# A change to a kernel

A Trainium2 kernel in raw Bass. Each change is traced through the code before it is run; then its result is given, and at the end why.

## The inputs

From the reference program:

~~~python
kernel_name = 'mk_seq_preln_d2_jaxref_r8_7530a3'
~~~

The reference program's inputs, by name, type and shape:

~~~text
L0_attn_h: float32 [4, 1024, 128]
L0_attn_Wqvk: float32 [128, 384]
L0_attn_Wo: float32 [128, 128]
L0_ffn_router_w: float32 [128, 8]
L0_ffn_gate_proj: float32 [8, 128, 352]
L0_ffn_up_proj: float32 [8, 128, 352]
L0_ffn_down_proj: float32 [8, 352, 128]
L1_attn_w_q: float32 [128, 128]
L1_attn_w_k: float32 [128, 32]
L1_attn_w_v: float32 [128, 32]
L1_attn_w_o: float32 [128, 128]
L1_attn_g: float32 [128]
L1_ffn_W1: float32 [128, 512]
L1_ffn_b1: float32 [512]
L1_ffn_quantum_phases: float32 [512]
L1_ffn_quantum_weights_real: float32 [512]
L1_ffn_quantum_weights_imag: float32 [512]
L1_ffn_W2: float32 [512, 128]
L1_ffn_b2: float32 [128]
~~~

## The kernel

This version passes the check below. Parts that the changes do not touch are left out, as marked.

~~~python
from contextlib import ExitStack
import numpy as np
import concourse.bass as bass
from concourse import mybir
F32 = mybir.dt.float32
BF16 = mybir.dt.bfloat16
ALU = mybir.AluOpType
ACT = mybir.ActivationFunctionType
AX = mybir.AxisListType.X
P = 128
B, S, D = 4, 1024, 128
H, HD, KV = 16, 8, 4
T = B * S // P
GT = 4
NG = T // GT
GW = GT * P
E, F0 = 8, 352
# ... lines 18 to 20 left out
LN_EPS = 1e-5
RMS_EPS = float(np.finfo(np.float32).eps)
# ... lines 23 to 25 left out
SPL = 3
CROSS = SPL * SPL * HD
KROWS = CROSS + SPL
SLOTS = 4
PR = 8
HALF = 512
# ... lines 32 to 36 left out
AT_ONE = 1
class Chain:
    def __init__(self, eng, sem, own_wait=False):
        self.eng, self.sem, self.start, self.n, self.own_wait = eng, sem, 0, 0, own_wait
    def done(self, ins):
        self.n += 1
        ins.then_inc(self.sem, 1)
        self.eng.wait_ge(self.sem, self.start + self.n)
        if self.own_wait:
            self.eng.nop(nofuse=True)
    def loop(self, turn, each):
        self.first = self.start + self.n
        self.start, self.n = self.first + turn * each, 0
    def end_loop(self, turns, each):
        assert self.n == each, (self.n, each)
        self.start, self.n = self.first + turns * each, 0
# ... lines 53 to 94 left out
def build(nc, h_in, Wqvk, Wo0, router_w, gate_proj, up_proj, down_proj, w_q, w_k, w_v, w_o, g_rms,
          W1, b1, phases, w_real, w_imag, W2, b2, rope, out):
    q_parts = [nc.dram_tensor(f"q_parts{l}", (SPL, P, B * S), BF16, kind="Internal").ap() for l in range(2)]
    k_parts = [nc.dram_tensor(f"k_parts{l}", (SPL, r, B * S), BF16, kind="Internal").ap()
# ... lines 99 to 101 left out
    with ExitStack() as ctx:
        def sb(name, shape, dt=F32):
            return ctx.enter_context(nc.sbuf_tensor(name, shape, dt))
# ... lines 105 to 108 left out
        v1 = sb("v1", [P, T, H * (HD + 1)])
        Q = sb("Q", [P, SLOTS, 4, S], BF16)
        K = sb("K", [P, SLOTS, 4, S], BF16)
# ... lines 112 to 120 left out
        hT_all = spare[:, 0:B * S]
        acts = spare[:, B * S:B * S + 6 * GW].rearrange("p (a c n) -> p a c n", a=2, c=len(FCH))
        gated = spare[:, B * S + 6 * GW:B * S + 8 * GW].rearrange("p (a n) -> p a n", a=2)
        act1 = spare[:, B * S:B * S + FC * GW].rearrange("p (c n) -> p c n", c=FC)
        spare_k = K[:, :, :, :].rearrange("p s j n -> p (s j n)").bitcast(F32)
        hid, arg, turns = (spare_k[:, n * FC * GW:(n + 1) * FC * GW].rearrange("p (c n) -> p c n", c=FC)
# ... lines 127 to 132 left out
        wr = sb("wr", [P, E])
        wg = sb("wg", [P, E, F0])
        wu = sb("wu", [P, E, F0])
        wd = sb("wd", [P, len(FCH), E, D])
        wq1 = sb("wq1", [P, D])
        wk1 = sb("wk1", [P, KV * HD])
        wv1 = sb("wv1", [P, KV * HD])
        wo1 = sb("wo1", [P, D])
        gcol = sb("gcol", [P, 1])
        w1 = sb("w1", [P, F1])
        w2 = sb("w2", [P, FC, D])
        b1c = sb("b1c", [P, FC])
        th = sb("th", [P, FC])
        wrl = sb("wrl", [P, FC])
# ... lines 147 to 158 stand in the diff
        rtmp = sb("rtmp", [P, GT])
        power = sb("power", [P, GT])
        tokens = sb("tokens", [P, GT, D])
        tokens2 = sb("tokens2", [P, GT, D])
        hT = sb("hT", [P, GW])
        aT = sb("aT", [P, GW])
        qk32 = probs[:, 0:2, :]
        rest = probs[:, 2:4, :]
        parts = spare[:, B * S:B * S + 2 * SPL * GW].bitcast(BF16)\
            .rearrange("p (two a c n) -> p two a c n", two=2, a=2, c=SPL)
        ew = sb("ew", [P, T, E])
        lower = sb("lower", [P, E, E])
        ra = sb("ra", [P, GT, E])
        rb = sb("rb", [P, GT, E])
        rc = sb("rc", [P, GT, E])
        r1 = sb("r1", [P, GT])
        r2 = sb("r2", [P, GT])
        cmp1 = sb("cmp1", [P, GT, E, E])
        cmp2 = sb("cmp2", [P, GT, E, E])
# ... lines 178 to 186 left out
        ps = ctx.enter_context(nc.psum_tensor("ps", [P, 8, 512], F32))
        def score_a(n):
            return ps[:, 2 * n:2 * n + 2, :].rearrange("p b n -> p (b n)")
        PV_BANK, MISC = 6, 7
        x_in = [sem(f"x_in{b}") for b in range(B)]
        wqvk_in, w_in = sem("wqvk_in"), sem("w_in")
        consts = sem("consts")
        vec, pool_own = sem("vector_own"), sem("gpsimd_own")
        names = ("normed", "turned", "h_ready", "stats", "stats_ready", "rstd_ready", "q_out", "k_out", "v_out",
# ... lines 196 to 202 stand in the diff
            s[l]["parts_written"] = [sem(f"parts_written{l}_{half}") for half in range(2)]
        loaded = [[sem(f"loaded{l}_{k}") for k in range(SLOTS)] for l in range(2)]
        pre = {n: sem("pre_" + n) for n in
               ("attn_staged", "a_turned", "a_ready", "wo_out", "stats", "rstd", "normed", "turned", "h_ready",
                "logits", "shifted", "exped", "weights")}
        moe = {n: sem("moe_" + n) for n in ("gate", "up", "silu", "mul", "down", "acc")}
        ff = {n: sem("ff_" + n) for n in
              ("attn_staged", "a_turned", "a_ready", "wo_out", "added", "stats", "rstd", "normed", "turned", "h_ready",
               "hidden", "arg", "hid", "turns", "reduced", "sine", "mixed", "relu", "y_out", "y_ready", "stored")}
        theta = {n: sem("theta_" + n) for n in ("reduced", "sines", "coef")}
        weights = [
            (wo0[:, :], Wo0), (wr[:, :], router_w),
            (wg[:, :, :], gate_proj.rearrange("e d f -> d e f")), (wu[:, :, :], up_proj.rearrange("e d f -> d e f")),
            *[(wd[0:w, c, :, :], down_proj[:, f:f + w, :].rearrange("e f d -> f e d")) for c, (f, w) in enumerate(FCH)],
            (wq1[:, :], w_q), (wk1[:, :], w_k), (wv1[:, :], w_v), (wo1[:, :], w_o), (gcol[:, :], g_rms),
            (w1[:, :], W1), (w2[:, :, :], W2.rearrange("(c p) d -> p c d", p=P)), (b1c[:, :], b1),
# ... lines 219 to 226 stand in the diff
            eng.nop(nofuse=True)
# ... lines 228 to 251 stand in the diff
                        heads = heads[:, 4 * q:4 * q + 4, :] if l == 0 else heads[:, q:H:KV, :]
                        for r in range(SPL):
                            row = (a * SPL + r) * HD
                            sp.dma_start(Q[row:row + HD, q, :, :], heads).then_inc(loaded[l][q], 16)
                            keys = k_parts[l][r, :, bass.ts(b, S)].rearrange("(h i) n -> i h n", i=HD)
                            keys = keys[:, 4 * q:4 * q + 4, :] if l == 0 else keys[:, q:q + 1, :]
                            sp.dma_start(K[row:row + HD, q, 0:keys.shape[1], :], keys).then_inc(loaded[l][q], 16)
                    w = (HD + 1) * (4 if l == 0 else 1)
                    sp.dma_start(V[:, q, :, 0:w], v1[:, bass.ts(b, 8), w * q:w * q + w]).then_inc(loaded[l][q], 16)
                def negmax_rows(q, g):
                    sp.wait_ge(sl["negmaxT_ready"], g + 1)
                    for c in range(SPL):
# ... lines 264 to 272 stand in the diff
                        g = 4 * b + q
                        if q == 0 or not final:
                            sp.wait_ge(sl["o_turned"], 2 * g + AT_ONE)
                            load(b if q == 0 else b + 1, (q + 3) % 4)
                        if q < 3 or not final:
                            negmax_rows((q + 1) % 4, g + 1)
                with sp.Fori(0, B - 1) as b:
                    batch(b, False)
                batch(B - 1, True)
            with sp.Fori(0, NG) as u:
                sp.wait_ge(ff["y_ready"], u + 1 + AT_ONE)
                sp.dma_start(out_dram[:, bass.ts(u, GT), :], y[:, :, :]).then_inc(ff["stored"], 16)
            sp.wait_ge(ff["stored"], 16 * NG + AT_ONE)
        @block.gpsimd
        def _(pool):
            own = Chain(pool, pool_own, own_wait=True)
            own.done(pool.memset(ident[:, :], 0.0))
            own.done(pool.memset(identb[:, :], 0.0))
# ... lines 291 to 297 stand in the diff
            pool.affine_select(out=causal[:, :], in_=causal[:, :], compare_op=ALU.is_ge, fill=MASKED, base=0,
# ... lines 299 to 305 stand in the diff
                pool.wait_ge(ready, u + 1)
# ... lines 307 to 339 stand in the diff
                own.done(pool.tensor_scalar(turns[:, c, :], arg[:, c, :], 1.0, ROUND, ALU.mult, ALU.add))
                pool.tensor_scalar(turns[:, c, :], turns[:, c, :], -ROUND, 1.0,
                                   ALU.add, ALU.mult).then_inc(ff["turns"], 1)
            def add_b2(u):
                pool.wait_ge(ff["stored"], 16 * u + AT_ONE)
                pool.tensor_tensor(y[:, :, :], x[:, bass.ts(u, GT), :],
                                   b2r[:, :].unsqueeze(1).broadcast_to([P, GT, D]), ALU.add)\
                    .then_inc(ff["added"], 1)
            def feed_forward(u, before=True, now=True, following=True, more=True):
                for c in range(FC):
                    if now:
                        turn_counts(u, c)
                    if c == 2 and more:
                        inverse(ff["stats"], ff["rstd"], u + 2)
                    if c == 1 and before:
                        add_b2(u - 1)
            inverse(ff["stats"], ff["rstd"], 0)
            inverse(ff["stats"], ff["rstd"], 1)
            feed_forward(0, before=False)
            with pool.Fori(0, NG - 3) as v:
                own.loop(v, 1 + FC)
                feed_forward(v + 1)
            own.end_loop(NG - 3, 1 + FC)
            feed_forward(NG - 2, more=False)
            feed_forward(NG - 1, following=False, more=False)
            feed_forward(NG, now=False, following=False, more=False)
        @block.tensor
        def _(pe):
            def turn(src, bank, done):
                for k in range(GT):
                    last = pe.transpose(ps[:, bank, k * P:(k + 1) * P], src[:, k, :], ident[:, :])
                last.then_inc(done, 1)
            def project(l):
# ... lines 373 to 376 left out
                else:
                    wq, wk, wv, rk, wd_v = wq1[:, :], wk1[:, :], wv1[:, :], KV * HD, KV * HD
                read = sl["rest_done"] if l == 0 else sl["qk_sb"]
# ... lines 380 to 382 left out
                def projected(u, half):
                    h, bank = (hT, aT)[half], 4 * half
                    pe.wait_ge(sl["h_ready"], u + 1)
                    if not isinstance(u, int) or u >= 2:
                        pe.wait_ge(read, 2 * u - 2 + AT_ONE)
                        pe.wait_ge(sl["v_taken"], u - 1 + AT_ONE)
                    pe.matmul(ps[:, bank + 1, :], wq, h[:, :], start=True, stop=True).then_inc(sl["q_out"], 1)
                    pe.matmul(ps[0:rk, bank + 2, :], wk, h[:, :], start=True, stop=True).then_inc(sl["k_out"], 1)
                    for k in range(GT):
                        last = pe.matmul(ps[:, bank + 3, k * wd_v:(k + 1) * wd_v], h[:, k * P:(k + 1) * P], wv,
                                         start=True, stop=True)
                    last.then_inc(sl["v_out"], 1)
                turned(0, 0)
                turned(1, 1)
                projected(0, 0)
                with pe.Fori(0, NG // 2 - 1) as v:
                    for half in range(2):
                        turned(2 * v + half + 2, half)
                        projected(2 * v + half + 1, 1 - half)
                projected(NG - 1, 1)
            def attention(l):
                sl, hd = s[l], LAYERS[l]
                G, nB = hd.G, 4 * hd.G
                rows = HD + 1
                def pass_a(quad, slot, j, i):
                    n = 32 * quad + 8 * j + i
                    buf = score_a(i % 2)
                    kj = j if l == 0 else 0
                    if not isinstance(n, int) or n >= 2:
                        pe.wait_ge(sl["max_done"], n - 1)
                    w = hd.keys(i)
                    for c in range(0, w, 512):
                        e = min(c + 512, w)
                        diag = hd.causal and e == w
                        last = pe.matmul(buf[:, c:e], Q[0:CROSS, slot, j, i * P:(i + 1) * P],
                                         K[0:CROSS, slot, kj, c:e], start=True, stop=not diag)
                        if diag:
                            last = pe.matmul(buf[:, w - P:w], identb[:, :], causal[:, :],
                                             start=False, stop=True)
                    last.then_inc(sl["scores"], 1)
                def pass_b(g, q, m, j):
# ... lines 424 to 429 left out
                    last = pe.matmul(ps[:, 4 + j % 2, c:HALF], K[0:KROWS, q, kj, t * P:(t + 1) * P],
                                     Q[0:KROWS, q, j, h * HALF + c:(h + 1) * HALF], start=True, stop=not diag)
                    if diag:
                        last = pe.matmul(ps[:, 4 + j % 2, c:c + P], causal[:, :], identb[:, :],
                                         start=False, stop=True)
                    last.then_inc(sl["scoresT"], 1)
                def pv(g, q, m):
                    h, t = hd.groups[m]
                    c = hd.cols(m)
                    if t == 0:
                        pe.wait_ge(sl["o_copied"], 2 * g + h + AT_ONE)
                    for j in range(4):
# ... lines 442 to 444 left out
                        last = pe.matmul(ps[32 * j:32 * j + rows, PV_BANK, c:HALF],
# ... lines 446 to 448 left out
                    last.then_inc(sl["pv_done"], 1)
                def negmax_turn(g, g_prev_norms):
                    pe.wait_ge(sl["negmax_ready"], g + 1)
                    pe.wait_ge(sl["attn_done"], g_prev_norms + AT_ONE)
# ... lines 453 to 455 left out
                def out_turn(g, h, turned_max):
                    pe.wait_ge(sl["o_copied"], 2 * g + h + 1 + AT_ONE)
                    pe.wait_ge(sl["attn_done"], 2 * g + h + AT_ONE)
                    pe.wait_ge(sl["negmaxT_ready"], turned_max)
                    for k in range(4):
                        last = pe.transpose(ps[:, MISC, k * P:(k + 1) * P], oT[:, k * P:(k + 1) * P], ident[:, :])
                    last.then_inc(sl["o_turned"], 1)
# ... lines 463 to 496 left out
            def prepare(u, stage):
                if stage == 0:
                    pe.wait_ge(pre["attn_staged"], u + 1)
                    pe.wait_ge(pre["h_ready"], u)
                    turn(tokens, 6, pre["a_turned"])
                elif stage == 1:
                    pe.wait_ge(pre["a_ready"], u + 1)
                    pe.wait_ge(pre["weights"], u)
                    for k in range(GT):
                        last = pe.matmul(ps[:, 7, k * D:(k + 1) * D], aT[:, k * P:(k + 1) * P], wo0[:, :],
                                         start=True, stop=True)
                    last.then_inc(pre["wo_out"], 1)
                elif stage == 2:
                    pe.wait_ge(pre["normed"], u + 1)
                    turn(tokens2, 6, pre["turned"])
                else:
                    pe.wait_ge(pre["h_ready"], u + 1)
                    for k in range(GT):
                        last = pe.matmul(ps[:, 7, k * E:(k + 1) * E], hT[:, k * P:(k + 1) * P], wr[:, :],
                                         start=True, stop=True)
                    last.then_inc(pre["logits"], 1)
            def gate_up(u, e):
                for c, (f, w) in enumerate(FCH):
# ... lines 520 to 522 left out
                    pe.wait_ge(moe["silu"], n + 1)
                    pe.matmul(ps[0:w, par, :], wg[:, e, f:f + w], moving,
                              start=True, stop=True).then_inc(moe["gate"], 1)
                    pe.wait_ge(moe["mul"], n + 1)
                    pe.matmul(ps[0:w, 2 + par, :], wu[:, e, f:f + w], moving,
                              start=True, stop=True).then_inc(moe["up"], 1)
            def down(u, e):
                n = E * u + e
                pe.wait_ge(moe["mul"], 3 * n + 5)
                pe.wait_ge(moe["acc"], n + 1)
                for k in range(GT):
                    for c, (f, w) in enumerate(FCH):
                        last = pe.matmul(ps[:, 4 + e % 2, k * D:(k + 1) * D],
                                         acts[0:w, e % 2, c, k * P:(k + 1) * P], wd[0:w, c, e, :],
                                         start=(c == 0), stop=(c == len(FCH) - 1))
                last.then_inc(moe["down"], 1)
# ... lines 539 to 546 left out
            def ff_prepare(u, stage):
# ... lines 548 to 550 left out
                elif stage == 1:
                    pe.wait_ge(ff["a_ready"], u + 1)
                    for k in range(GT):
                        pe.matmul(ps[:, 1, k * D:(k + 1) * D], aT[:, k * P:(k + 1) * P], wo1[:, :],
                                  start=True, stop=False)
                        last = pe.matmul(ps[:, 1, k * D:(k + 1) * D], aT[:, k * P:(k + 1) * P], ident[:, :],
                                         start=False, stop=True)
                    last.then_inc(ff["wo_out"], 1)
# ... lines 559 to 568 left out
            def ff_out(u, c):
                pe.wait_ge(ff["relu"], FC * u + c + 1)
                if c == 0:
                    pe.wait_ge(ff["y_ready"], u + AT_ONE)
                for k in range(GT):
                    last = pe.matmul(ps[:, 6, k * D:(k + 1) * D], act1[:, c, k * P:(k + 1) * P], w2[:, c, :],
                                     start=(c == 0 and k == 0), stop=(c == FC - 1), skip_group_check=True)
                last.then_inc(ff["y_out"], 1)
# ... lines 577 to 597 left out
            pe.wait_ge(consts, 5)
# ... lines 599 to 614 left out
            with pe.Fori(0, NG - 3) as v:
                feed_forward(v + 1)
            feed_forward(NG - 2, more=False)
            feed_forward(NG - 1, following=False, more=False)
            feed_forward(NG, now=False, following=False, more=False)
        @block.scalar
        def _(act):
# ... lines 622 to 624 left out
            act.sem_inc(moe["silu"], 2)
            for l in range(2):
                act.sem_inc(s[l]["exp_done"], 2)
            def project(l):
                sl = s[l]
                nh = H if l == 0 else KV
                rows = (P, P if l == 0 else KV * HD)
                def input_of(u, half):
                    h = (hT, aT)[half]
                    act.wait_ge(sl["turned"], u + 1)
                    if not isinstance(u, int) or u >= 2:
                        act.wait_ge(sl["v_out"], u - 1)
                    if l == 0:
                        act.activation(h[:, :], ps[:, 4 * half, :], ACT.Copy).then_inc(sl["h_ready"], 1)
                    else:
                        act.activation(h[:, :], ps[:, 4 * half, :], ACT.Copy, scale=gcol[:, 0:1])\
# ... lines 641 to 647 stand in the diff
                            act.wait_ge(sl[("q_out", "k_out")[n]], u + 1)
                            src = ps[0:r, 4 * half + 1 + n, :]
                        else:
                            act.wait_ge(sl["qk_sb"], 2 * u + n + 1 + AT_ONE)
                            src = qk32[0:r, n, :]
                        act.activation(parts[0:r, half, n, 0, :], src, ACT.Copy).then_inc(sl["hi_done"], 1)
                    if more:
                        input_of(u + 2, half)
                    act.wait_ge(sl["v_out"], u + 1)
                    act.activation(v1[:, bass.ts(u, GT), 0:nh * (HD + 1)]
                                   .rearrange("p t (h i) -> p t h i", i=HD + 1)[:, :, :, 0:HD],
                                   ps[:, 4 * half + 3, 0:GT * nh * HD].rearrange("p (t h i) -> p t h i", t=GT, i=HD),
                                   ACT.Copy).then_inc(sl["v_taken"], 1)
                    for n in range(2):
                        r = rows[n]
                        act.wait_ge(sl["rest_done"], 2 * u + n + 1 + AT_ONE)
                        act.activation(parts[0:r, half, n, 1, :], rest[0:r, n, :], ACT.Copy)\
# ... lines 665 to 673 stand in the diff
                sl, hd = s[l], LAYERS[l]
                G, nB = hd.G, 4 * hd.G
                def negmax_copy(g):
                    act.wait_ge(sl["negmaxT_psum"], g + 1)
                    if not isinstance(g, int) or g > 0:
                        act.wait_ge(sl["negmax_rows"], 16 * SPL * g)
# ... lines 680 to 682 left out
                def batch(b, final):
                    for q in range(4):
                        g = 4 * b + q
                        for ev in hd.events:
                            if ev[0] == "B":
# ... lines 688 to 695 left out
                            elif ev[0] == "OC":
                                act.wait_ge(sl["pv_done"], G * g + hd.last_of_half[ev[1]] + 3)
                                act.activation(oT[:, :], ps[:, PV_BANK, :], ACT.Copy)\
                                    .then_inc(sl["o_copied"], 1)
                            elif ev[0] == "MC" and not (final and q == 3):
                                negmax_copy(g + 1)
                with act.Fori(0, B - 1) as b:
                    batch(b, False)
                batch(B - 1, True)
            def prepare(u, stage):
                if stage == 0:
                    act.wait_ge(pre["a_turned"], u + 1)
                    act.activation(aT[:, :], ps[:, 6, :], ACT.Copy).then_inc(pre["a_ready"], 1)
                elif stage == 2:
                    act.wait_ge(pre["turned"], u + 1)
                    act.wait_ge(pre["logits"], u)
                    act.activation(hT[:, :], ps[:, 6, :], ACT.Copy)
                    act.activation(hT_all[:, bass.ts(u, GW)], ps[:, 6, :], ACT.Copy).then_inc(pre["h_ready"], 1)
                elif stage == 3:
                    act.wait_ge(pre["shifted"], u + 1)
                    act.activation(rb[:, :, :], ra[:, :, :], ACT.Exp).then_inc(pre["exped"], 1)
            def experts(u, more):
                for e in range(E):
                    for c, (f, w) in enumerate(FCH):
                        n = 3 * (E * u + e) + c
                        par = (3 * e + c) % 2
                        act.wait_ge(moe["gate"], n + 1)
                        act.wait_ge(moe["mul"], n + 1)
                        act.activation(gated[0:w, par, :], ps[0:w, par, :], ACT.Silu).then_inc(moe["silu"], 1)
                    if more and e in (1, 5, 7):
                        prepare(u + 1, e // 2)
            act.wait_ge(consts, 5)
# ... lines 728 to 739 left out
            def ff_prepare(u, stage):
                if stage == 0:
                    act.wait_ge(ff["a_turned"], u + 1 + AT_ONE)
                    act.activation(aT[:, :], ps[:, 0, :], ACT.Copy).then_inc(ff["a_ready"], 1)
                else:
                    act.wait_ge(ff["turned"], u + 1)
                    act.activation(hT_all[:, bass.ts(u, GW)], ps[:, 7, :], ACT.Copy).then_inc(ff["h_ready"], 1)
# ... lines 747 to 787 left out
        def _(dve):
            own = Chain(dve, vec)
            dve.sem_inc(moe["mul"], 2)
            dve.sem_inc(moe["acc"], 2)
            for l in range(2):
                dve.sem_inc(s[l]["pv_done"], 2)
            def reduce_angle(dst, src):
                own.done(dve.tensor_scalar(tc1[:, :], src, 1.0 / TWO_PI, ROUND, ALU.mult, ALU.add))
                own.done(dve.tensor_scalar(tc1[:, :], tc1[:, :], ROUND, None, ALU.subtract))
                own.done(dve.scalar_tensor_tensor(tc2[:, :], tc1[:, :], -C1, src, ALU.mult, ALU.add))
                own.done(dve.scalar_tensor_tensor(tc2[:, :], tc1[:, :], -C2, tc2[:, :], ALU.mult, ALU.add))
                own.done(dve.tensor_scalar(dst, tc2[:, :], PI_IN, -PI_IN, ALU.min, ALU.max))
            def phases_terms():
                dve.wait_ge(w_in, 16 * len(weights))
                reduce_angle(thr[:, :], th[:, :])
                own.done(dve.tensor_scalar(thc[:, :], thr[:, :], float(np.pi / 2), None, ALU.add))
                own.done(dve.scalar_tensor_tensor(argb[:, :], b1c[:, :], 0.1, thr[:, :], ALU.mult, ALU.add))
                own.done(dve.tensor_scalar(argb[:, :], argb[:, :], 1.0 / TWO_PI, None, ALU.mult))
# ... lines 806 to 808 left out
                own.done(dve.tensor_tensor(cos_th[:, :], cos_th[:, :], wrl[:, :], ALU.mult))
                own.done(dve.tensor_tensor(sin_th[:, :], sin_th[:, :], wim[:, :], ALU.mult))
                own.done(dve.tensor_tensor(cos_th[:, :], cos_th[:, :], sin_th[:, :], ALU.add))
                own.done(dve.scalar_tensor_tensor(coef[:, :], cos_th[:, :], 0.1, wim[:, :], ALU.mult, ALU.mult))
            def statistics(u, ready):
                apart(dve)
                for k in range(GT):
                    last = dve.bn_stats(stats[:, k, :], x[:, u * GT + k, :])
                own.done(last)
                apart(dve)
                for k in range(GT):
                    last = dve.bn_aggr(mv[:, k, :], stats[:, k, :])
                last.then_inc(ready, 1)
            def normalise(u, rstd_ready, dst, done):
                dve.wait_ge(rstd_ready, u + 1)
                for k in range(GT):
                    last = dve.tensor_scalar(dst[:, k, :], x[:, u * GT + k, :], mv[:, k, 0:1], rstd[:, k:k + 1],
                                             ALU.subtract, ALU.mult)
                last.then_inc(done, 1)
# ... lines 828 to 846 stand in the diff
                        last = dve.tensor_scalar(tokens[:, k, :], x[:, u * GT + k, :], mv_all[:, u * GT + k, 0:1],
                                                 rstd_all[:, bass.ds(u * GT + k, 1)], ALU.subtract, ALU.mult)
                    last.then_inc(sl["normed"], 1)
                def body(u, half, more):
                    src = [ps[0:rows[n], 4 * half + 1 + n, :] for n in range(2)]
                    if l == 1:
                        for n, out_sem in enumerate(("q_out", "k_out")):
                            dve.wait_ge(sl[out_sem], u + 1)
                            dve.wait_ge(sl["rest_done"], 2 * u + AT_ONE)
                            dve.tensor_tensor(qk32[0:rows[n], n, :], src[n], ropeT[0:rows[n], half * GW:(half + 1) * GW],
                                              ALU.mult).then_inc(sl["qk_sb"], 1)
                            src[n] = qk32[0:rows[n], n, :]
                        if more:
                            norm(u + 2)
                    dve.wait_ge(sl["split_done"], 2 * u + AT_ONE)
                    for n in range(2):
                        dve.wait_ge(sl["hi_done"], 2 * u + n + 1)
                        dve.tensor_tensor(rest[0:rows[n], n, :], src[n], parts[0:rows[n], half, n, 0, :], ALU.subtract)\
                            .then_inc(sl["rest_done"], 1)
                    if l == 0 and more:
                        norm(u + 2)
                    for n in range(2):
# ... lines 869 to 877 stand in the diff
                for half in range(2):
                    body(NG - 2 + half, half, False)
            def attention(l):
                sl, hd = s[l], LAYERS[l]
                def row_max(quad, j, i, par):
# ... lines 883 to 886 left out
                def negmax_split(g, par):
                    dve.wait_ge(sl["max_done"], 32 * g + 32)
                    if not isinstance(g, int) or g > 0:
                        dve.wait_ge(sl["negmaxT_psum"], g)
                    mx = rowmax[:, par, :]
                    own.done(dve.tensor_scalar(negmax[:, 0, :], mx, -1.0, None, ALU.mult))
                    own.done(dve.scalar_tensor_tensor(negrest[:, :], mx, -1.0, negmax[:, 0, :],
                                                      ALU.mult, ALU.subtract))
# ... lines 895 to 897 left out
                def normalise_out(g, b, q, h):
                    dve.wait_ge(sl["o_turned"], 2 * g + h + 1 + AT_ONE)
                    o = ps[:, MISC, :].rearrange("p (k j c) -> p k j c", k=4, c=32)
                    own.done(dve.reciprocal(rden[:, :, :], o[:, :, :, HD]))
                    dst = attn[:, bass.ds(8 * b + 4 * h, 4), :]
                    dst = dst.rearrange("p k (a c i) -> p k a c i", a=4, c=4)
                    dst = dst[:, :, q, :, :] if l == 0 else dst[:, :, :, q, :]
                    dve.tensor_tensor(dst, o[:, :, :, 0:HD], rden[:, :, :].unsqueeze(3).broadcast_to([P, 4, 4, HD]),
                                      ALU.mult).then_inc(sl["attn_done"], 1)
# ... lines 907 to 932 left out
            def prepare(u, stage):
                if stage == 0:
                    dve.tensor_copy(tokens[:, :, :], attn[:, bass.ts(u, GT), :]).then_inc(pre["attn_staged"], 1)
                elif stage == 1:
                    dve.wait_ge(pre["wo_out"], u + 1)
# ... lines 938 to 940 left out
                    dve.wait_ge(pre["stats"], u + 1)
                    normalise(u, pre["rstd"], tokens2, pre["normed"])
                elif stage == 3:
                    dve.wait_ge(pre["logits"], u + 1)
# ... lines 945 to 948 left out
                    dve.tensor_tensor(ra[:, :, :], lg, over_e(r1[:, :]), ALU.subtract).then_inc(pre["shifted"], 1)
                    dve.wait_ge(pre["exped"], u + 1)
# ... lines 951 to 953 left out
                    mine = rb[:, :, :].unsqueeze(3).broadcast_to([P, GT, E, E])
                    other = rb[:, :, :].unsqueeze(2).broadcast_to([P, GT, E, E])
                    dve.tensor_tensor(cmp1[:, :, :, :], other, mine, ALU.is_gt)
                    own.done(dve.tensor_tensor(cmp2[:, :, :, :], other, mine, ALU.is_equal))
                    own.done(dve.tensor_tensor(cmp2[:, :, :, :], cmp2[:, :, :, :],
                                               lower[:, :, :].unsqueeze(1).broadcast_to([P, GT, E, E]), ALU.mult))
                    own.done(dve.tensor_tensor(cmp1[:, :, :, :], cmp1[:, :, :, :], cmp2[:, :, :, :], ALU.add))
                    own.done(dve.tensor_reduce(ra[:, :, :], cmp1[:, :, :, :], AX, ALU.add))
                    own.done(dve.scalar_tensor_tensor(rc[:, :, :], ra[:, :, :], 2.0, rb[:, :, :],
                                                      ALU.is_lt, ALU.mult))
                    own.done(dve.tensor_reduce(r1[:, :], rc[:, :, :], AX, ALU.add))
                    own.done(dve.reciprocal(r2[:, :], r1[:, :]))
                    dve.tensor_tensor(ew[:, bass.ts(u, GT), :], rc[:, :, :], over_e(r2[:, :]), ALU.mult)\
                        .then_inc(pre["weights"], 1)
            def multiply(u, e):
                for c, (f, w) in enumerate(FCH):
                    n = 3 * (E * u + e) + c
                    par = (3 * e + c) % 2
                    if c == 0 and e:
                        dve.wait_ge(moe["down"], E * u + e - 1 + AT_ONE)
                    dve.wait_ge(moe["silu"], n + 3)
                    dve.wait_ge(moe["up"], n + 1)
                    dve.tensor_tensor(acts[0:w, e % 2, c, :], ps[0:w, 2 + par, :], gated[0:w, par, :], ALU.mult)\
                        .then_inc(moe["mul"], 1)
            def accumulate(u, e):
                n = E * u + e
                dve.wait_ge(moe["down"], n + 1 + AT_ONE)
                dve.wait_ge(moe["acc"], n + 2)
                if e == 0:
                    dve.wait_ge(pre["weights"], u + 1)
                for k in range(GT):
                    xs = x[:, u * GT + k, :]
# ... lines 986 to 991 stand in the diff
                    if e:
                        accumulate(u, e - 1)
                    if more and e in (0, 3):
                        prepare(u + 1, e // 2)
# ... lines 996 to 1008 stand in the diff
            own.end_loop(NG - 1, chain)
            experts(NG - 1, False)
            dve.wait_ge(moe["acc"], E * NG + 2)
            project(1)
            attention(1)
            dve.wait_ge(s[1]["attn_done"], 2 * NQ + AT_ONE)
            def ff_prepare(u, stage):
                if stage == 0:
                    dve.wait_ge(ff["a_turned"], u + AT_ONE)
                    dve.tensor_copy(tokens[:, :, :], attn[:, bass.ts(u, GT), :]).then_inc(ff["attn_staged"], 1)
                elif stage == 1:
                    xs = x[:, bass.ts(u, GT), :]
                    dve.wait_ge(ff["wo_out"], u + 1)
                    own.done(dve.tensor_tensor(xs, xs, ps[:, 1, :].rearrange("p (t d) -> p t d", t=GT), ALU.add))
                    statistics(u, ff["stats"])
                else:
                    dve.wait_ge(ff["stats"], u + 1)
                    if not isinstance(u, int) or u > 0:
                        dve.wait_ge(ff["turned"], u)
                    normalise(u, ff["rstd"], tokens2, ff["normed"])
# ... lines 1029 to 1032 left out
            def mixed(u, c):
                dve.wait_ge(ff["sine"], FC * u + c + 1)
                a = arg[:, c, :]
                dve.scalar_tensor_tensor(a, a, coef[:, c:c + 1], hid[:, c, :], ALU.mult, ALU.add)\
                    .then_inc(ff["mixed"], 1)
            def finish(u):
                dve.wait_ge(ff["y_out"], FC * u + 2 * FC)
                dve.wait_ge(ff["added"], u + 1)
                dve.tensor_tensor(y[:, :, :], y[:, :, :], ps[:, 6, :].rearrange("p (t d) -> p t d", t=GT),
                                  ALU.add).then_inc(ff["y_ready"], 1)
# ... lines 1043 to 1078 left out
    return np.ascontiguousarray(np.tile(factor.T, (H, 1)), dtype=np.float32)
# ... lines 1080 to 1095 left out
~~~

## The check

Each version is built for the chip and then run in the instruction-level simulator with its race detector on. The run must end, and the outputs must be finite and agree with the reference within bounds. A version can fail by a data race, a semaphore race, a deadlock, NaN or inf, wrong values, a read of memory that it has not written, or a refusal by the build. The simulator fills memory that was never written with NaN and refuses most reads of bytes that still belong to an earlier tile.

## Change 1, to the kernel above

~~~diff
--- before.py
+++ after.py
@@ -147,12 +147,15 @@
         wim = sb("wim", [P, FC])
         b2r = sb("b2r", [P, D])
         ropeT = sb("ropeT", [P, S])
-        stats_all = sb("stats_all", [P, T, 6])
+        BT = T // B
+        stats_b = sb("stats_b", [P, BT, 6])
         mv_all = sb("mv_all", [P, T, 2])
         rstd_all = sb("rstd_all", [P, T])
-        rtmp_all = sb("rtmp_all", [P, T])
-        rms_all = sb("rms_all", [P, T])
-        power_all = sb("power_all", [P, T])
+        rtmp_b = sb("rtmp_b", [P, T])
+        power_b = sb("power_b", [P, T // B])
+        mv1 = sb("mv1", [P, GT, 2])
+        rms = sb("rms", [P, GT])
+        rtmp1 = sb("rtmp1", [P, GT])
         stats = sb("stats", [P, GT, 6])
         mv = sb("mv", [P, GT, 2])
         rstd = sb("rstd", [P, GT])
@@ -196,7 +199,7 @@
                  "qk_sb", "v_taken", "hi_done", "rest_done", "mid_done", "split_done", "scores", "max_done", "negmax_ready", "negmaxT_psum",
                  "negmaxT_ready", "negmax_rows", "scoresT", "exp_done", "pv_done", "o_copied", "o_turned",
                  "attn_done")
-        from_one = ("qk_sb", "v_taken", "rest_done", "split_done", "o_copied", "o_turned",
+        from_one = ("rstd_ready", "qk_sb", "v_taken", "rest_done", "split_done", "o_copied", "o_turned",
                     "attn_done")
         s = [{n: sem(f"{n}{l}") for n in names} for l in range(2)]
         for l in range(2):
@@ -219,8 +222,7 @@
             (th[:, :], phases), (wrl[:, :], w_real), (wim[:, :], w_imag),
             (b2r[:, :], b2.rearrange("(a d) -> a d", a=1).broadcast_to([P, D])), (ropeT[:, :], rope),
         ]
-        starting = [s[l][n] for l in range(2) for n in from_one] + [n for l in range(2) for n in s[l]["parts_written"]] + \
-            [moe["down"]] + \
+        starting = [s[l][n] for l in range(2) for n in from_one] + [moe["down"]] + \
             [ff[n] for n in ("arg", "y_ready", "a_turned", "stored")]
         block = ctx.enter_context(nc.Block())
         def apart(eng):
@@ -228,24 +230,13 @@
         @block.sync
         def _(sp):
             for b in range(B):
-                tiles = slice(b * (T // B), (b + 1) * (T // B))
+                tiles = slice(b * BT, (b + 1) * BT)
                 sp.dma_start(x[:, tiles, :], x_dram[:, tiles, :]).then_inc(x_in[b], 16)
             for semaphore in starting:
                 sp.sem_inc(semaphore, 1)
             sp.sem_inc(ff["y_out"], FC)
             for l in range(2):
                 sl = s[l]
-                rows_k = P if l == 0 else KV * HD
-                with sp.Fori(0, NG // 2) as v:
-                    for half in range(2):
-                        u = 2 * v + half
-                        sp.wait_ge(sl["split_done"], 2 * u + 2 + AT_ONE)
-                        sp.dma_start(q_parts[l][:, :, bass.ts(u, GW)].rearrange("c p n -> p c n"),
-                                     parts[:, half, 0, :, :]).then_inc(sl["parts_written"][half], 16)
-                        sp.dma_start(k_parts[l][:, :, bass.ts(u, GW)].rearrange("c p n -> p c n"),
-                                     parts[0:rows_k, half, 1, :, :]).then_inc(sl["parts_written"][half], 16)
-                for half in range(2):
-                    sp.wait_ge(sl["parts_written"][half], 32 * (NG // 2) + AT_ONE)
                 def load(b, q):
                     for a in range(SPL):
                         heads = q_parts[l][a, :, bass.ts(b, S)].rearrange("(h i) n -> i h n", i=HD)
@@ -264,9 +255,15 @@
                         sp.dma_start(Q[CROSS + c:CROSS + c + 1, q, :, :].rearrange("c j (i n) -> c (j i) n", n=P),
                                      negmaxT[32 * c:32 * c + 32, :]).then_inc(sl["negmax_rows"], 16)
                 sp.wait_ge(consts, 6)
+                sp.wait_ge(sl["v_taken"], 2 + AT_ONE)
+                for half in range(2):
+                    sp.wait_ge(sl["parts_written"][half], 32)
+                for q in range(2):
+                    load(0, q)
                 sp.wait_ge(sl["v_taken"], NG + AT_ONE)
-                for q in range(3):
-                    load(0, q)
+                for half in range(2):
+                    sp.wait_ge(sl["parts_written"][half], 32 * (NG // 2))
+                load(0, 2)
                 negmax_rows(0, 0)
                 def batch(b, final):
                     for q in range(4):
@@ -291,7 +288,7 @@
             own.done(pool.memset(causal[:, :], 0.0))
             own.done(pool.memset(lower[:, :, :], 0.0))
             own.done(pool.memset(power[:, :], -0.5))
-            own.done(pool.memset(power_all[:, :], -0.5))
+            own.done(pool.memset(power_b[:, :], -0.5))
             for m in (ident, identb):
                 pool.affine_select(out=m[:, :], in_=m[:, :], compare_op=ALU.not_equal, fill=1.0, base=0,
                                    pattern=[[-1, P]], channel_multiplier=1).then_inc(consts, 1)
@@ -299,7 +296,7 @@
                                pattern=[[-1, P]], channel_multiplier=1).then_inc(consts, 1)
             pool.affine_select(out=lower[:, :, :], in_=lower[:, :, :], compare_op=ALU.is_ge, fill=1.0, base=0,
                                pattern=[[-1, E], [1, E]], channel_multiplier=0).then_inc(consts, 1)
-            pool.memset(v1[:, :, :], 1.0).then_inc(consts, 1)
+            pool.memset(v1[:, :, HD::HD + 1], 1.0).then_inc(consts, 1)
             pool.wait_ge(consts, 5)
             apart(pool)
             def inverse(ready, done, u):
@@ -307,33 +304,51 @@
                 apart(pool)
                 own.done(pool.tensor_scalar(rtmp[:, :], mv[:, :, 1], LN_EPS, 1.0, ALU.add, ALU.mult))
                 pool.tensor_tensor(rstd[:, :], rtmp[:, :], power[:, :], ALU.pow).then_inc(done, 1)
-            def inverse_all(l):
-                pool.wait_ge(s[l]["stats_ready"], 1)
+            def inverse_of_batches():
+                for b in range(B):
+                    pool.wait_ge(s[0]["stats_ready"], b + 1)
+                    apart(pool)
+                    tiles = slice(b * BT, (b + 1) * BT)
+                    own.done(pool.tensor_scalar(rtmp_b[:, tiles], mv_all[:, tiles, 1], LN_EPS, 1.0, ALU.add, ALU.mult))
+                    own.done(pool.tensor_tensor(rstd_all[:, tiles], rtmp_b[:, tiles], power_b[:, :], ALU.pow))
+                    pool.sem_inc(s[0]["rstd_ready"], 1)
+            def inverse_rms(u):
+                pool.wait_ge(s[1]["stats_ready"], u + 1)
                 apart(pool)
-                var = mv_all[:, :, 1]
-                own.done(pool.tensor_scalar(rtmp_all[:, :], var, LN_EPS, 1.0, ALU.add, ALU.mult))
-                if l == 0:
-                    pool.tensor_tensor(rstd_all[:, :], rtmp_all[:, :], power_all[:, :], ALU.pow)\
-                        .then_inc(s[l]["rstd_ready"], 1)
-                    return
-                own.done(pool.tensor_tensor(rms_all[:, :], rtmp_all[:, :], power_all[:, :], ALU.pow))
-                own.done(pool.tensor_tensor(rtmp_all[:, :], var, rms_all[:, :], ALU.mult))
-                own.done(pool.tensor_tensor(rtmp_all[:, :], rtmp_all[:, :], rms_all[:, :], ALU.mult))
-                own.done(pool.tensor_scalar(rtmp_all[:, :], rtmp_all[:, :], RMS_EPS, 1.0, ALU.add, ALU.mult))
-                own.done(pool.tensor_tensor(rtmp_all[:, :], rtmp_all[:, :], power_all[:, :], ALU.pow))
-                pool.tensor_tensor(rstd_all[:, :], rms_all[:, :], rtmp_all[:, :], ALU.mult)\
-                    .then_inc(s[l]["rstd_ready"], 1)
-            inverse_all(0)
-            pool.wait_ge(s[0]["rstd_ready"], 1)
-            apart(pool)
-            pool.memset(K[64:96, :, :, :], 1.0).then_inc(consts, 1)
+                var = mv1[:, :, 1]
+                own.done(pool.tensor_scalar(rtmp1[:, :], var, LN_EPS, 1.0, ALU.add, ALU.mult))
+                own.done(pool.tensor_tensor(rms[:, :], rtmp1[:, :], power[:, :], ALU.pow))
+                own.done(pool.tensor_tensor(rtmp1[:, :], var, rms[:, :], ALU.mult))
+                own.done(pool.tensor_tensor(rtmp1[:, :], rtmp1[:, :], rms[:, :], ALU.mult))
+                own.done(pool.tensor_scalar(rtmp1[:, :], rtmp1[:, :], RMS_EPS, 1.0, ALU.add, ALU.mult))
+                own.done(pool.tensor_tensor(rtmp1[:, :], rtmp1[:, :], power[:, :], ALU.pow))
+                own.done(pool.tensor_tensor(rstd_all[:, bass.ts(u, GT)], rms[:, :], rtmp1[:, :], ALU.mult))
+                pool.sem_inc(s[1]["rstd_ready"], 1)
+            def write_parts(l):
+                sl = s[l]
+                rows_k = P if l == 0 else KV * HD
+                with pool.Fori(0, NG // 2) as v:
+                    for half in range(2):
+                        u = 2 * v + half
+                        pool.wait_ge(sl["split_done"], 2 * u + 2 + AT_ONE)
+                        pool.dma_start(q_parts[l][:, :, bass.ts(u, GW)].rearrange("c p n -> p c n"),
+                                       parts[:, half, 0, :, :]).then_inc(sl["parts_written"][half], 16)
+                        pool.dma_start(k_parts[l][:, :, bass.ts(u, GW)].rearrange("c p n -> p c n"),
+                                       parts[0:rows_k, half, 1, :, :]).then_inc(sl["parts_written"][half], 16)
+            own.done(pool.memset(K[64:96, 0:2, :, :], 1.0))
+            inverse_of_batches()
+            pool.memset(K[64:96, 2:4, :, :], 1.0).then_inc(consts, 1)
             pool.wait_ge(consts, 6)
             apart(pool)
-            with pool.Fori(0, NG) as u:
-                own.loop(u, 1)
-                inverse(pre["stats"], pre["rstd"], u)
-            own.end_loop(NG, 1)
-            inverse_all(1)
+            write_parts(0)
+            inverse(pre["stats"], pre["rstd"], 0)
+            with pool.Fori(0, NG - 1) as u:
+                own.loop(u, 8)
+                inverse(pre["stats"], pre["rstd"], u + 1)
+                inverse_rms(u)
+            own.end_loop(NG - 1, 8)
+            inverse_rms(NG - 1)
+            write_parts(1)
             def turn_counts(u, c):
                 pool.wait_ge(ff["arg"], FC * u + c + 1 + AT_ONE)
                 apart(pool)
@@ -641,7 +656,8 @@
                             .then_inc(sl["h_ready"], 1)
                 def body(v, half, more):
                     u = 2 * v + half
-                    act.wait_ge(sl["parts_written"][half], 32 * v + AT_ONE)
+                    if not isinstance(v, int) or v > 0:
+                        act.wait_ge(sl["parts_written"][half], 32 * v)
                     for n in range(2):
                         r = rows[n]
                         if l == 0:
@@ -665,9 +681,11 @@
                             .then_inc(sl["mid_done"], 1)
                 for half in range(2):
                     input_of(half, half)
-                with act.Fori(0, NG // 2 - 1) as v:
+                for half in range(2):
+                    body(0, half, True)
+                with act.Fori(0, NG // 2 - 2) as v:
                     for half in range(2):
-                        body(v, half, True)
+                        body(v + 1, half, True)
                 for half in range(2):
                     body(NG // 2 - 1, half, False)
             def attention(l):
@@ -828,19 +846,22 @@
             def project(l):
                 sl = s[l]
                 rows = (P, P if l == 0 else KV * HD)
-                for b in range(B):
-                    if l == 0:
-                        dve.wait_ge(x_in[b], 16)
-                        apart(dve)
-                    with dve.Fori(0, T // B) as t:
-                        dve.bn_stats(stats_all[:, t + b * (T // B), :], x[:, t + b * (T // B), :])\
-                            .then_inc(sl["stats"], 1)
-                dve.wait_ge(sl["stats"], T)
-                apart(dve)
-                for t in range(T):
-                    last = dve.bn_aggr(mv_all[:, t, :], stats_all[:, t, :])
-                last.then_inc(sl["stats_ready"], 1)
+                def statistics_of_batch(b):
+                    dve.wait_ge(x_in[b], 16)
+                    apart(dve)
+                    for k in range(BT):
+                        last = dve.bn_stats(stats_b[:, k, :], x[:, b * BT + k, :])
+                    own.done(last)
+                    apart(dve)
+                    for k in range(BT):
+                        last = dve.bn_aggr(mv_all[:, b * BT + k, :], stats_b[:, k, :])
+                    own.done(last)
+                    dve.sem_inc(sl["stats_ready"], 1)
                 def norm(u):
+                    if l == 1:
+                        dve.wait_ge(sl["rstd_ready"], u + 1 + AT_ONE)
+                    elif isinstance(u, int) and u < 2:
+                        dve.wait_ge(sl["rstd_ready"], 1 + AT_ONE)
                     if not isinstance(u, int) or u > 0:
                         dve.wait_ge(sl["turned"], u)
                     for k in range(GT):
@@ -869,9 +890,14 @@
                         dve.wait_ge(sl["mid_done"], 2 * u + n + 1)
                         dve.tensor_tensor(parts[0:rows[n], half, n, 2, :], rest[0:rows[n], n, :],
                                           parts[0:rows[n], half, n, 1, :], ALU.subtract).then_inc(sl["split_done"], 1)
-                dve.wait_ge(sl["rstd_ready"], 1)
+                if l == 0:
+                    statistics_of_batch(0)
                 norm(0)
                 norm(1)
+                if l == 0:
+                    for b in range(1, B):
+                        statistics_of_batch(b)
+                    dve.wait_ge(sl["rstd_ready"], B + AT_ONE)
                 with dve.Fori(0, NG // 2 - 1) as v:
                     for half in range(2):
                         body(2 * v + half, half, True)
@@ -986,6 +1012,18 @@
                     last = dve.scalar_tensor_tensor(xs, ps[:, 4 + e % 2, k * D:(k + 1) * D],
                                                     ew[:, u * GT + k, e:e + 1], xs, ALU.mult, ALU.add)
                 last.then_inc(moe["acc"], 1)
+            def statistics_rms(u):
+                dve.wait_ge(s[1]["rstd_ready"], u + AT_ONE)
+                dve.wait_ge(moe["acc"], E * u + E + 2)
+                apart(dve)
+                for k in range(GT):
+                    last = dve.bn_stats(stats[:, k, :], x[:, u * GT + k, :])
+                own.done(last)
+                apart(dve)
+                for k in range(GT):
+                    last = dve.bn_aggr(mv1[:, k, :], stats[:, k, :])
+                own.done(last)
+                dve.tensor_copy(mv_all[:, bass.ts(u, GT), :], mv1[:, :, :]).then_inc(s[1]["stats_ready"], 1)
             def experts(u, more):
                 for e in range(E):
                     multiply(u, e)
@@ -996,13 +1034,14 @@
                 accumulate(u, E - 1)
                 if more:
                     prepare(u + 1, 3)
+                statistics_rms(u)
             project(0)
             phases_terms()
             attention(0)
             dve.wait_ge(s[0]["attn_done"], 2 * NQ + AT_ONE)
             for stage in range(4):
                 prepare(0, stage)
-            chain = 2 + 11
+            chain = 2 + 11 + 2
             with dve.Fori(0, NG - 1) as u:
                 own.loop(u, chain)
                 experts(u, True)
~~~

### Trace

1. The diff, in order.
 - Buffers: `stats_all`, `rtmp_all`, `rms_all`, `power_all` go. `stats_b` [P,8,6], `rtmp_b` [P,32], `power_b` [P,8], `mv1`, `rms`, `rtmp1` come.
 - `rstd_ready` joins `from_one`; `parts_written` leaves `starting`.
 - SP: part writes leave; two loads come early, the third later.
 - Pool: `power_b` memset, strided `v1` memset, `K` memset in two halves, `inverse_of_batches`, `inverse_rms`, `write_parts`, a loop of 8 chain steps.
 - Scalar: `body(0, half)` is peeled and `parts_written` waits lose AT_ONE.
 - Vector `project`: per-batch statistics and new waits in `norm`.
 - Vector MoE: `statistics_rms` is added and `chain` becomes 15.

2. Constants: T = 32, BT = 8, GT = 4, NG = 8, GW = 512. Removed bytes per partition are 768+128+128+128 = 1152. Added are 192+128+32+32+16+16 = 416. Space shrinks.

3. Do the ones columns of `v1` survive? `v1[:, :, HD::HD + 1]` names columns 8, 17, ..., 143. The `v1` activation writes `[:, :, :, 0:HD]` for 16 heads in layer 0, so all 144 columns exist. Layer 1 rewrites four heads in columns 0..35 and keeps 8, 17, 26, 35, and its loads take exactly those 36. The memset still brings `consts` to 5.

4. K rows 72..74 must hold 1. `own.done(pool.memset(K[64:96, 0:2, :, :], 1.0))` completes before pool goes on. The slot 2:4 memset raises `consts` to 6, and SP has `sp.wait_ge(consts, 6)` before its first load. Both halves are therefore complete.

5. Layer 0 statistics. Vector runs `statistics_of_batch(0)`; the `own.done(last)` after `bn_aggr` precedes `dve.sem_inc(sl["stats_ready"], 1)`. Pool waits 1, computes tiles 0..7, waits for its own write, and increments `rstd_ready`. `norm(0)` and `norm(1)` read tiles 0..3 and 4..7 after `wait_ge(..., 2)`.
 Can 2 be met without the SP start increment? Pool's second increment needs `stats_ready` at 2, which Vector issues only after `norm(1)`. So 2 means SP plus batch 0. The later wait for 5 needs all five increments and precedes the loop that reads tiles 8..31 without a wait.

6. Overlap inside `mv_all`: Vector writes tiles 16..23 while pool reads 8..15, which are different bytes. `stats_b` is rewritten only after the previous `bn_aggr` completed through `own.done`. `rtmp_b` is sliced per batch. The `pow` operands are all [P,8] in SBUF, legal for GpSimd. `power_b` is memset with a completed own step.

7. Can `norm(1)` hang? It waits `turned` at 1, which TensorE gives after `normed`; the identities came with `consts` 5, before pool's statistics work. Batches 1..3 depend only on `x_in`. No cycle arises.

8. `write_parts`: for u = 0 pool waits `split_done` at 3, for u = 7 at 17. Vector increments twice per u, and its own `wait_ge(split_done, 2 * u + AT_ONE)` at u = 0 orders the SP increment first. `mid_done` and `hi_done` put Scalar's writes ahead of that. Both DMAs follow the wait on the pool queue.

9. `parts` reuse. Half 0 at v = 1 waits 32, v = 2 waits 64, v = 3 waits 96. The Scalar loop has 2 trips, giving bodies 1 and 2; bodies 0 and 3 are static. The Trainium skill's DMA page warns that completion increments of transfers sharing a semaphore can mix before either has landed. Can v = 1 transfers help reach 32? They need `split_done` of u = 2 or 3, hence Scalar's hi copy, hence Scalar's wait at 32 in that half. They cannot be in flight before 32 is complete. SP's waits at 32 and 128 are exact for the same reason.

10. Early loads. `load(0, 0)` and `load(0, 1)` read DRAM columns 0..1023, written by u = 0 and 1, under `parts_written` 32 in both halves. V comes from tiles 0..7, under `v_taken` 3; SP issued the start increment itself, so that count needs both Scalar writes. Concurrent writes go to columns from 1024 and tiles from 8.

11. Could `spare` share bytes with Q? Its definition is left out. Its used length is 4096 + 4096 fp32 = 32 KiB, and Q is also 32 KiB. If they coincided, `parts` would occupy bytes 16384..28671, while Q slots 0 and 1 end at 16383. Only slot 2 would meet `parts`, and `load(0, 2)` waits for 128 on both halves, after every DMA read. `hT_all` would meet slots 0 and 1, but its MoE readers finish before `project(1)` through `dve.wait_ge(moe["acc"], E * NG + 2)`. Either layout holds.

12. First `parts` write of layer 1 has no `parts_written` wait. Ordering against MoE use comes through that same `acc` wait, then `normed`, `turned`, `h_ready`, `q_out` and `qk_sb`. Layer 0's part reads had been waited for by SP before attention 0 could load slot 2.

13. `statistics_rms(u)`. It waits `moe["acc"]` at 8u + 10: start 2 plus 8(u+1), so x is final. The `rstd_ready` wait is u + 1: at u = 0 only SP's increment can exist, at u = 3 SP plus three, at u = 7 eight. Pool then has finished reading `mv1`. `stats` is shared with `prepare`, but `dve.wait_ge(pre["stats"], u + 1)` closes that reader first. `tensor_copy` reads `mv1` after `own.done`, and its completion raises `stats_ready`.

14. Pool order in MoE: `inverse(0)`, then per trip `inverse(u+1)` and `inverse_rms(u)`. Vector in trip u does `prepare(u+1)` first and `statistics_rms(u)` last. They match; the last `inverse_rms(7)` pairs with `experts(7, False)`. `write_parts(0)` ends after projection and blocks nothing in attention.

15. Chain counts. Pool: 1 in `inverse` plus 7 in `inverse_rms` = 8, equal to `own.loop(u, 8)`. Vector: the former 13 plus two `own.done` = 15. The assertion in `end_loop` holds.

16. Layer 1 `norm(u)` waits u + 2, at u = 7 nine = SP plus eight. That covers `rstd_all` and, through `stats_ready`, the `mv_all` copy. Pool's rewriting of `rstd_all` follows layer 0's reads through `pre["stats"]`. Removed waits were `stats` at T and `rstd_ready` at 1; steps 5 and 13 replace them. The RMS formula is unchanged, only by groups of four tiles.

17. The riskiest access is the early load of slots 0 and 1 during projection, closed by `sp.wait_ge(sl["parts_written"][half], 32)` with `sp.wait_ge(sl["v_taken"], 2 + AT_ONE)`. No fault was found on the printed lines. The remaining doubt is in left-out lines and aliases. The forecast is a pass.

Verdict before the run: it passes the check (chance of passing: 86 in 100).

### Result

The version failed with a data race.

~~~text
PsumBankConflict: PSUM bank conflict (core 0): PE WRITE(ps) and the earlier Activation READ(ps) both use PSUM bank 2, partitions 0-31, and nothing orders them: the earlier instruction is Activation instruction #61 and engine PE is only synchronized with Activation instructions through #57.
Prior Instruction I-9696 : ACT Activation wait:S[k_out0]>=7 out=[dt.bfloat16@Q_set+9728:[[16384, 128], [1, 512]]] in=[dt.float32@ps_set+1024:[[4096, 128], [1, 512]], 0, 1, 0] func=ActivationFunctionType.Copy  update:S[hi_done0]++1
Current Instruction I-1251 :  PE Matmult out=[dt.float32@ps_set+1024:[[4096, 128], [1, 256]]] in=[dt.bfloat16@K_set:[[16384, 72], [1, 256]], dt.bfloat16@Q_set+128:[[16384, 72], [1, 128]]] start_tensor_calc=True stop_tensor_calc=False tile_size=(128, 128) tile_position=(0, 0) 
~~~

## Trying a fix

The PE Matmult reads Q at offset 128: layer 0, slot 0, `i` = 1, so `score_a(1)` and bank 2. The Activation, #61, waits `k_out0` at 7: the hi copy of u = 6, half 0, bank 2. `n` = 1 brings no `max_done` wait in `pass_a`. PE's last projection, u = 7, waits for `rest_done` 13 and `v_taken` 7, so only readers through u = 5 are covered. Slot 0 likely gated the rest: it used to load after `v_taken` at `NG + AT_ONE` and all parts. The change loads it after `v_taken` 3 and `parts_written` 32. PE must see the last readers of banks 0 to 7 finish. The end of `project` serves both layers; `read` means `rest_done` or `qk_sb`. Delaying the loads would undo the change.

~~~diff
--- before.py
+++ after.py
@@ -416,4 +416,6 @@
                         projected(2 * v + half + 1, 1 - half)
                 projected(NG - 1, 1)
+                pe.wait_ge(read, 2 * NG + AT_ONE)
+                pe.wait_ge(sl["v_taken"], NG + AT_ONE)
             def attention(l):
                 sl, hd = s[l], LAYERS[l]
~~~

The counts are 17 for `read` and 9 for `v_taken`: one start increment plus all 16 or 8 reads. In layer 0 each `rest_done` follows its `hi_done`, so both readers of banks 1, 2, 5 and 6 are covered; `v_taken` covers the rest. Neither count needs an attention instruction, so no cycle arises, and no space is added. The early loads stay. The remaining risk is a second race that the first hid, likely around left-out attention lines or buffers. Chance of passing: 85 in 100.

The patched version passed the check.

The run confirms that the two waits close the bank conflict and cause no deadlock; the patched version was not run on a chip. The patch cures the fault and keeps the early loads. It orders slightly more than the rule asks: the first scores use banks 0 to 3, yet also wait for the readers of banks 4 to 7. "Slot 0 likely gated the rest" guesses at left-out PE lines. Layer 1's pair was not tested alone.

## Why change 1 failed

The deciding rule is that two engines on one PSUM bank and quadrant must be ordered, whichever bytes each wants next. It comes from the message and from the Trainium skill's PSUM page. Before the change the first score matmuls were protected by way of the slot load (inferred, since PE's wait for that load is among the left-out lines), which came after every part had been written and so after every hi copy. A chip is exposed too: overlap raises `PSUM_COLLISION` and corrupts reads, and an early matmul would overwrite the key projection.

The trace in hindsight. Step 10 stopped short. It took the early `load(0, 0)` and `load(0, 1)` and checked DRAM columns and V tiles; step 11 added SBUF overlap. Neither asked what the loads release on PE: score matmuls into PSUM banks that projection still uses. Step 16's list of removed waits missed the second meaning of `parts_written` at its full count, which also proved that the hi copies had left PSUM. Step 17 picked the right place, the early load, but closed it with waits that cover only the loaded data.

The printed code shows it: `score_a` uses banks 0 to 3, projection uses `4 * half + 1 + n`, and `pass_a` skips `max_done` for n below 2.

Step 11's supposition about the alias holds: the message puts the hi copy at Q_set+9728, which is 8192 + 1536, in slot 2. Its sentence that only slot 2 would meet `parts` is false: slot 3 starts at byte 24576 and `parts` runs to 28671. This does no harm, because SP issues the load of slot 3 after `load(0, 2)` and so after the waits for 128.

To carry over. When a load is moved before the end of a phase, follow it to the engine it releases, and check that its accesses are still ordered after the other engines' last reads and writes in every PSUM bank and quadrant that it then uses, not only after the loaded bytes.
